# A change to a kernel

A Trainium2 kernel in raw Bass. Each change is traced through the code before it is run; then its result is given, and at the end why.

## The inputs

The reference program's inputs, by name, type and shape:

~~~text
L0_attn_x: float32 [1, 2048, 128]
L0_attn_Wq: float32 [128, 128]
L0_attn_bq: float32 [128]
L0_attn_Wk: float32 [128, 128]
L0_attn_bk: float32 [128]
L0_attn_Wv: float32 [128, 128]
L0_attn_bv: float32 [128]
L0_attn_q_conv: float32 [128, 4]
L0_attn_k_conv: float32 [128, 4]
L0_attn_v_conv: float32 [128, 4]
L0_attn_Wa: float32 [128, 16]
L0_attn_ba: float32 [16]
L0_attn_Wb: float32 [128, 16]
L0_attn_bb: float32 [16]
L0_attn_Wg: float32 [128, 128]
L0_attn_bg: float32 [128]
L0_attn_gn_scale: float32 [128]
L0_attn_gn_bias: float32 [128]
L0_attn_Wo: float32 [128, 128]
L0_attn_bo: float32 [128]
L0_ffn_Wr1: float32 [128, 64]
L0_ffn_br1: float32 [64]
L0_ffn_ln_scale: float32 [64]
L0_ffn_ln_bias: float32 [64]
L0_ffn_Wr2: float32 [64, 8]
L0_ffn_br2: float32 [8]
L0_ffn_W1: float32 [8, 128, 1024]
L0_ffn_b1: float32 [8, 1024]
L0_ffn_W2: float32 [8, 512, 128]
L0_ffn_b2: float32 [8, 128]
L1_attn_ln1_scale: float32 [128]
L1_attn_ln1_bias: float32 [128]
L1_attn_Wq: float32 [128, 16, 8]
L1_attn_bq: float32 [16, 8]
L1_attn_Wk: float32 [128, 16, 8]
L1_attn_bk: float32 [16, 8]
L1_attn_Wv: float32 [128, 16, 8]
L1_attn_bv: float32 [16, 8]
L1_attn_Wo: float32 [16, 8, 128]
L1_attn_bo: float32 [128]
L1_attn_ln2_scale: float32 [128]
L1_attn_ln2_bias: float32 [128]
L1_attn_W1: float32 [128, 512]
L1_attn_b1: float32 [512]
L1_attn_W2: float32 [512, 128]
L1_attn_b2: float32 [128]
L1_ffn_Win: float32 [128, 64]
L1_ffn_bin_: float32 [64]
L1_ffn_W1: float32 [64, 16]
L1_ffn_b1: float32 [64, 16]
L1_ffn_W2: float32 [64, 16]
L1_ffn_b2: float32 [64]
L1_ffn_Wout: float32 [64, 128]
L1_ffn_bout: float32 [128]
L2_attn_wq: float32 [128, 128]
L2_attn_wk: float32 [128, 128]
L2_attn_wv: float32 [128, 128]
L2_attn_wgq: float32 [128, 64]
L2_attn_wgk: float32 [128, 64]
L2_attn_wgv: float32 [128, 64]
L2_attn_r_out_w: float32 [64, 128]
L2_attn_gate_local_w: float32 [16, 8]
L2_attn_gate_remote_w: float32 [16, 8]
L2_attn_w_out: float32 [128, 128]
L2_ffn_W_r: float32 [128, 128]
L2_ffn_W_k: float32 [128, 128]
L2_ffn_W_v: float32 [128, 128]
L2_ffn_mu_r: float32 [128]
L2_ffn_mu_k: float32 [128]
L3_attn_Wq: float32 [128, 1024]
L3_attn_Wkv: float32 [128, 2048]
L3_attn_Wo: float32 [1024, 128]
L3_attn_bo: float32 [128]
L3_ffn_attn_nw: float32 [128]
L3_ffn_attn_nb: float32 [128]
L3_ffn_wg: float32 [128, 8]
L3_ffn_inter_w: float32 [8, 128, 512]
L3_ffn_inter_b: float32 [8, 512]
L3_ffn_output_w: float32 [8, 512, 128]
L3_ffn_output_b: float32 [8, 128]
L3_ffn_res_inter_w: float32 [128, 512]
L3_ffn_res_inter_b: float32 [512]
L3_ffn_res_output_w: float32 [512, 128]
L3_ffn_res_output_b: float32 [128]
L3_ffn_res_coef: float32 [128, 2]
~~~

## The kernel

This version passes the check below. Parts that the changes do not touch are left out, as marked.

~~~python
import math
from contextlib import ExitStack, contextmanager
import concourse.bass as bass
from concourse import mybir
F32 = mybir.dt.float32
ALU = mybir.AluOpType
ACT = mybir.ActivationFunctionType
AX = mybir.AxisListType
ds = bass.ds
P = 128
TOK = 2048
CH = 512
NCH = TOK // CH
NT = TOK // P
# ... lines 15 to 44 left out
    at, n = {}, 0
# ... lines 46 to 48 left out
        at[name] = n
        n += rows
    return at, -(-n // P)
def constants(nc, m, inp, alloc, x_dram):
    at, tiles = row_of_vectors()
    m.at = at
    m.ident = alloc("ident", [P, P])
# ... lines 56 to 63 left out
    m.col = lambda name, i=0, n=P: m.cols[0:n, at[name] + i:at[name] + i + 1]
    with ExitStack() as own:
        rows = own.enter_context(sbuf(nc, "vector_rows", [P, tiles, P]))
        turned = own.enter_context(psum(nc, "vectors_turned", [P, tiles, CH]))
        with stage(nc, "rows_zeroed", "ones_set", "shaped", "rows_loaded", "vectors_turned", "cols_ready",
# ... lines 69 to 71 left out
            def _(pool):
# ... lines 73 to 79 left out
                pool.affine_select(out=m.pick[:].rearrange("p e (h d) -> p e h d", d=HD),
                                   in_=m.pick[:].rearrange("p e (h d) -> p e h d", d=HD),
                                   compare_op=ALU.is_equal, fill=0.0, base=0,
# ... lines 83 to 92 left out
                pool.affine_select(out=m.hdiv[:], in_=m.hdiv[:], compare_op=ALU.is_ge, fill=0.0, base=31,
                                   pattern=[[32, 4]], channel_multiplier=-1).then_inc(shaped, 1)
            def load(eng, names):
                for name in names:
                    tile, r = divmod(at[name], P)
# ... lines 98 to 114 left out
            def _(dve):
# ... lines 116 to 122 left out
                dve.tensor_reduce(m.eye8[:], m.ident[:].rearrange("p (h e) -> p e h", e=HD),
                                  AX.X, ALU.max).then_inc(cols_ready, 1)
            @block.tensor
            def _(pe):
                pe.wait_ge(shaped, 6)
                pe.wait_ge(rows_loaded, 16 * len(VECTORS))
                for t in range(tiles):
                    pe.transpose(turned[:, t, 0:P], rows[:, t, :], m.ident[:]).then_inc(vectors_turned, 1)
def turn_in(nc, m):
    with ExitStack() as own:
        ps = own.enter_context(psum(nc, "x_turned", [P, NCH, CH]))
        with stage(nc, "x_turned", "xT_ready") as (block, x_turned, xT_ready):
            @block.tensor
            def _(pe):
                for n in range(NT):
                    c, k = divmod(n, CH // P)
                    pe.transpose(ps[:, c, k * P:(k + 1) * P], m.xn[:, n * P:(n + 1) * P], m.ident[:]).then_inc(x_turned, 1)
# ... lines 140 to 144 left out
def turn_out(nc, m, out_dram):
    with ExitStack() as own:
        xtm = own.enter_context(sbuf(nc, "y_token_major", [P, NT, P]))
        ps = own.enter_context(psum(nc, "y_turned", [P, NCH, CH]))
        with stage(nc, "y_turned", "y_copied", "y_stored") as (block, y_turned, y_copied, y_stored):
            @block.tensor
            def _(pe):
                for n in range(NT):
                    c, k = divmod(n, CH // P)
                    pe.transpose(ps[:, c, k * P:(k + 1) * P], m.x[:, n * P:(n + 1) * P], m.ident[:]).then_inc(y_turned, 1)
# ... lines 155 to 237 left out
    sb = lambda name, shape: own.enter_context(sbuf(nc, name, shape))
# ... lines 239 to 248 left out
def l0_project(nc, m, r, w):
    with ExitStack() as own:
        sb = lambda name, shape: own.enter_context(sbuf(nc, name, shape))
# ... lines 252 to 255 left out
        ps = own.enter_context(psum(nc, "proj", [P, 2, 4, CH]))
# ... lines 257 to 260 left out
        with stage(nc, "padded", "projected", "biased", "tap", "silued", "squared", "summed", "rooted", "logged",
# ... lines 262 to 299 left out
            def _(act):
                def add_bias(i):
                    for c in range(NCH):
                        act.wait_ge(projected, i * NCH + c + 1)
                        act.activation(raw[:, i % 2, 3 + c * CH:3 + (c + 1) * CH], ps[:, i % 2, c, :], ACT.Identity,
                                       bias=m.col(QKV[i][1])).then_inc(biased, 1)
# ... lines 306 to 329 left out
        with stage(nc, "widened", "bias_turned", "bias_ready", "a_logits", "b_logits", "g_logits", "a_ready", "b_ready", "g_ready", "used") as (
# ... lines 331 to 346 left out
            def _(act):
# ... lines 348 to 353 left out
                for c in range(NCH):
                    act.wait_ge(g_logits, c + 1)
                    act.activation(r.gate[:, cs(c)], ps[:, 0, c, :], ACT.Silu, bias=m.col("L0_attn_bg")).then_inc(g_ready, 1)
# ... lines 357 to 374 left out
        sb = lambda name, shape: own.enter_context(sbuf(nc, name, shape))
# ... lines 376 to 446 left out
def l0_output(nc, m, inp, r):
    with ExitStack() as own:
        sb = lambda name, shape: own.enter_context(sbuf(nc, name, shape))
# ... lines 450 to 453 left out
        ps = own.enter_context(psum(nc, "group_sums", [P, CH]))
        po = own.enter_context(psum(nc, "out_proj", [P, NCH, CH]))
        with stage(nc, "summed", "over_heads", "std_ready", "chain", "gated", "projected", "added") as (
# ... lines 457 to 470 left out
            def _(dve):
# ... lines 472 to 485 left out
                link(dve.tensor_tensor(st[:, 6:7], st[:, 4:5], m.col("L0_attn_gn_scale"), ALU.mult))
                link(dve.tensor_scalar(r.o[:], r.o[:], st[:, 5:6], st[:, 6:7], ALU.add, ALU.mult))
                for c in range(NCH):
                    dve.scalar_tensor_tensor(out=r.o[:, cs(c)], in0=r.o[:, cs(c)], scalar=m.col("L0_attn_gn_bias"),
                                             in1=r.gate[:, cs(c)], op0=ALU.add, op1=ALU.mult).then_inc(gated, 1)
                for c in range(NCH):
                    dve.wait_ge(projected, c + 1)
                    dve.scalar_tensor_tensor(out=m.x[:, cs(c)], in0=po[:, c, :], scalar=m.col("L0_attn_bo"),
# ... lines 494 to 497 left out
def expert_weights(nc, m, h, width, w, bias, k, renormalize, wT, kept=None, post=None):
    SH = [P, NT, EXPERTS]
    SQ = [P, NT, EXPERTS, EXPERTS]
    with ExitStack() as own:
        sb = lambda name, shape: own.enter_context(sbuf(nc, name, shape))
# ... lines 503 to 509 left out
        with stage(nc, "lower_set", "lower_shaped", "logits_ready", "less_max", "exp_ready", "chain", "w_ready", "w_turned", "m_turned",
# ... lines 511 to 514 left out
            def _(pool):
                pool.memset(lower[:], 1.0).then_inc(lower_set, 1)
                pool.wait_ge(lower_set, 1)
                pool.affine_select(out=lower[:], in_=lower[:], compare_op=ALU.is_gt, fill=0.0, base=0,
                                   pattern=[[1, EXPERTS], [-1, EXPERTS]], channel_multiplier=0).then_inc(lower_shaped, 1)
            @block.tensor
            def _(pe):
# ... lines 522 to 527 left out
                for n in range(NT):
                    c, k4 = divmod(n, CH // P)
                    mm = pe.transpose(turned[0:EXPERTS, c, k4 * P:(k4 + 1) * P], p[:, n, :], m.ident[:])
                mm.then_inc(w_turned, 1)
                if kept is not None:
                    pe.wait_ge(w_copied, 1)
                    for n in range(NT):
                        c, k4 = divmod(n, CH // P)
                        mm = pe.transpose(turned[0:EXPERTS, c, k4 * P:(k4 + 1) * P], sel[:, 0, n, :], m.ident[:])
# ... lines 537 to 579 left out
def expert_sum(nc, m, src, w1, w2, halves, b1, b2, wT, scan=None):
    HT = halves * FT
    with ExitStack() as own:
        sb = lambda name, shape: own.enter_context(sbuf(nc, name, shape))
# ... lines 584 to 594 left out
        with stage(nc, "w_loaded0", "w_loaded1", "bias_ready", "up_ready", "activated", "hid_ready",
# ... lines 596 to 623 left out
            def _(pool):
                if scan:
                    pool.wait_ge(z_set, 2)
                def one(e, par, last):
# ... lines 628 to 639 left out
            def _(pe):
# ... lines 641 to 651 left out
                def one(e, par, last):
                    pe.wait_ge(loaded[par], (e - par) * 16 + 32)
                    for c in range(NCH):
# ... lines 655 to 665 left out
                        ahead = scan and not (last and c >= 2)
# ... lines 667 to 678 left out
            def _(act):
                def copy_kq(batch, half, part):
                    act.wait_ge(kq_spread, batch * 4 + part + 1)
                    k = part % 2 * 4
                    act.activation(scan.kq[:, half, part // 2, k:k + 4, :, :].rearrange("p e t j -> p (e t j)"), scan.ps[:],
# ... lines 684 to 687 left out
                def one(e, par, last):
                    act.wait_ge(bias_ready, e + 1)
                    for c in range(NCH):
# ... lines 691 to 705 left out
                        if scan and not (last and c >= 2):
# ... lines 707 to 711 left out
            def _(dve):
                def row(i, e, c):
                    dve.wait_ge(spread, i - 1 if c >= 2 else e * NCH)
                    dve.tensor_scalar(wrow[:, c % 2, :], wT[:, cs(c)], m.ident[0:EXPERTS, ds(e, 1)], None, ALU.mult)\
# ... lines 716 to 737 left out
                if not scan:
                    def plain(e, par, last):
# ... lines 740 to 757 left out
                def one(e, par, last):
# ... lines 759 to 792 left out
def layer0_router(nc, m, inp, wT, loads):
    with ExitStack() as own:
        sb = lambda name, shape: own.enter_context(sbuf(nc, name, shape))
# ... lines 796 to 800 left out
        with psum(nc, "router_up", [R, NCH, CH]) as ps, stage(nc, "up", "biased") as (block, up, biased):
# ... lines 802 to 806 left out
            def _(act):
                for c in range(NCH):
                    act.wait_ge(up, c + 1)
                    act.activation(h[:, cs(c)], ps[:, c, :], ACT.Identity, bias=m.col("L0_ffn_br1", 0, R)).then_inc(biased, 1)
        layernorm(nc, m, h, h, 1e-6, width=R, scale=m.col("L0_ffn_ln_scale", 0, R), bias=m.col("L0_ffn_ln_bias", 0, R),
# ... lines 812 to 815 left out
        sb = lambda name, shape: own.enter_context(sbuf(nc, name, shape))
# ... lines 817 to 839 left out
def layer3_experts(nc, m, inp):
    CAP = max(4, TOK // EXPERTS)
    with ExitStack() as own:
        sb = lambda name, shape: own.enter_context(sbuf(nc, name, shape))
# ... lines 844 to 849 left out
        layernorm(nc, m, m.xn, y, 1e-12, scale=m.col("L3_ffn_attn_nw"), bias=m.col("L3_ffn_attn_nb"),
# ... lines 851 to 853 left out
        with psum(nc, "coef_logits", [P, 2, CH]) as cps, psum(nc, "res_up", [P, 4, CH]) as ups, \
# ... lines 855 to 858 left out
            def _(dve):
# ... lines 860 to 866 left out
                for c in range(NCH):
                    dve.wait_ge(down, c + 1)
                    dve.scalar_tensor_tensor(out=cf[:, 0, cs(c)], in0=yps[:, c % 2, :], scalar=m.col("L3_ffn_res_output_b"),
# ... lines 870 to 892 left out
            def _(act):
# ... lines 894 to 897 left out
                for c in range(NCH):
                    if c >= 2:
                        act.wait_ge(down, c - 1)
                    for f in range(FT):
                        act.wait_ge(up, c * FT + f + 1)
                        act.activation(hid[:, c % 2, f, :], ups[:, f, :], ACT.Gelu_apprx_tanh,
                                       bias=m.col("L3_ffn_res_inter_b", f)).then_inc(hidden, 1)
        expert_sum(nc, m, y, inp["L3_ffn_inter_w"], inp["L3_ffn_output_w"], 1, "L3_ffn_inter_b", "L3_ffn_output_b", wT)
def hidden_mlp(nc, m, src, wa, wb, b1, b2, base):
    with ExitStack() as own:
        hid = own.enter_context(sbuf(nc, "mlp_hidden", [P, 2, FT, CH]))
        ups, yps = own.enter_context(psum(nc, "mlp_up", [P, 4, CH])), own.enter_context(psum(nc, "mlp_down", [P, 2, CH]))
        with stage(nc, "up", "hidden", "down", "based", "added") as (block, up, hidden, down, based, added):
# ... lines 911 to 924 left out
            def _(act):
                for c in range(NCH):
                    if c >= 2:
                        act.wait_ge(down, c - 1)
                    for f in range(FT):
                        act.wait_ge(up, c * FT + f + 1)
                        act.activation(hid[:, c % 2, f, :], ups[:, f, :], ACT.Gelu_apprx_tanh, bias=m.col(b1, f))\
                           .then_inc(hidden, 1)
            @block.gpsimd
            def _(pool):
                for c in range(NCH):
                    pool.tensor_tensor(m.x[:, cs(c)], m.x[:, cs(c)], base[:, cs(c)], ALU.add).then_inc(based, 1)
            @block.vector
            def _(dve):
                for c in range(NCH):
                    dve.wait_ge(down, c + 1)
                    dve.wait_ge(based, c + 1)
                    dve.scalar_tensor_tensor(out=m.x[:, cs(c)], in0=yps[:, c % 2, :], scalar=m.col(b2),
                                             in1=m.x[:, cs(c)], op0=ALU.add, op1=ALU.add).then_inc(added, 1)
def layer1_attention(nc, m, inp):
    KEPS = 1e-3
    with ExitStack() as own:
        sb = lambda name, shape: own.enter_context(sbuf(nc, name, shape))
# ... lines 948 to 955 left out
        layernorm(nc, m, m.xn, y, 1e-6, scale=m.col("L1_attn_ln1_scale"), bias=m.col("L1_attn_ln1_bias"), loads=loads)
# ... lines 957 to 960 left out
        with ExitStack() as inner:
# ... lines 962 to 964 left out
            with stage(nc, "kv_tokens", "q_logits", "kv_raw", "k_ready", "v_ready", "kv_sum", "ones_set", "blocks", "q_ready",
# ... lines 966 to 990 left out
                def _(act):
                    for c in range(NCH):
                        act.wait_ge(q_logits, c + 1)
                        act.activation(q[:, cs(c)], qps[:, c, :], ACT.Relu, bias=m.col("L1_attn_bq")).then_inc(q_biased, 1)
# ... lines 995 to 1016 left out
        with ExitStack() as inner:
# ... lines 1018 to 1020 left out
            with stage(nc, "num_ready", "den_ready", "logged", "inverted", "attn_ready", "projected", "res_ready", "res_biased") as (
# ... lines 1022 to 1047 left out
                def _(dve):
                    def residual(c):
                        dve.wait_ge(projected, c + 1)
                        dve.scalar_tensor_tensor(out=xres[:, cs(c)], in0=ops[:, c % 2, :], scalar=m.col("L1_attn_bo"),
# ... lines 1052 to 1060 left out
        layernorm(nc, m, xres, y, 1e-6, scale=m.col("L1_attn_ln2_scale"), bias=m.col("L1_attn_ln2_bias"),
                  loads=[(wa[:], inp["L1_attn_W1"]), (wb[:], inp["L1_attn_W2"].rearrange("(t p) n -> p t n", p=P))])
        hidden_mlp(nc, m, y, wa, wb, "L1_attn_b1", "L1_attn_b2", xres)
def layer1_ffn(nc, m, inp):
# ... lines 1065 to 1067 left out
    with ExitStack() as own:
        sb = lambda name, shape: own.enter_context(sbuf(nc, name, shape))
# ... lines 1070 to 1078 left out
        with stage(nc, "ones_set", "shaped", "scaled", "units_in", "units_ready", "spread", "hidden", "summed", "biased",
# ... lines 1080 to 1082 left out
            def _(pool):
# ... lines 1084 to 1087 left out
                pool.affine_select(out=v, in_=v, compare_op=ALU.is_equal, fill=0.0, base=0,
                                   pattern=[[-PER, UT], [-1, PER], [0, INNER]], channel_multiplier=1).then_inc(shaped, 1)
                pool.affine_select(out=unit_cols[:], in_=unit_cols[:], compare_op=ALU.is_ge, fill=0.0, base=0,
                                   pattern=[[P, UT], [-INNER, U]], channel_multiplier=1).then_inc(shaped, 1)
                pool.wait_ge(shaped, 2)
                pool.affine_select(out=unit_cols[:], in_=unit_cols[:], compare_op=ALU.is_ge, fill=0.0, base=INNER - 1,
                                   pattern=[[-P, UT], [INNER, U]], channel_multiplier=-1).then_inc(shaped, 1)
            @block.tensor
            def _(pe):
# ... lines 1097 to 1102 left out
                def add_up(k):
                    c, i = divmod(k, UT)
# ... lines 1105 to 1109 left out
                for k in range(NCH * UT):
                    c, i = divmod(k, UT)
# ... lines 1112 to 1124 left out
            def _(act):
                for k in range(NCH * UT):
                    c, i = divmod(k, UT)
# ... lines 1128 to 1130 left out
                    act.activation(hid[:, k % 2, :], hps[:, k % 2, :], ACT.Relu, bias=m.col("L1_ffn_b1", i),
                                   scale=m.col("L1_ffn_W1", i)).then_inc(hidden, 1)
            @block.vector
            def _(dve):
                dve.wait_ge(shaped, 3)
                for i in range(UT):
                    dve.tensor_scalar(unit_cols[:, i, :], unit_cols[:, i, :], m.col("L1_ffn_W2", i), None, ALU.mult)\
                       .then_inc(scaled, 1)
                for c in range(NCH):
                    dve.wait_ge(units_in, c + 1)
                    dve.tensor_scalar(s[:, cs(c)], sps[:, c % 2, :], m.col("L1_ffn_bin_", 0, U), None, ALU.add)\
                       .then_inc(units_ready, 1)
                for c in range(NCH):
                    dve.wait_ge(summed, (c + 1) * UT)
                    dve.tensor_scalar(g[:, cs(c)], gps[:, c % 2, :], m.col("L1_ffn_b2", 0, U), None, ALU.add).then_inc(biased, 1)
                for c in range(NCH):
                    dve.wait_ge(out_ready, c + 1)
                    dve.scalar_tensor_tensor(out=m.x[:, cs(c)], in0=ops[:, c % 2, :], scalar=m.col("L1_ffn_bout"),
                                             in1=m.x[:, cs(c)], op0=ALU.add, op1=ALU.add).then_inc(added, 1)
def layer2_ffn(nc, m, inp):
    with ExitStack() as own:
        sb = lambda name, shape: own.enter_context(sbuf(nc, name, shape))
# ... lines 1153 to 1159 left out
        ps = own.enter_context(psum(nc, "rk", [P, 4, CH]))
        vps = own.enter_context(psum(nc, "v", [P, 2, CH]))
        mus = ("L2_ffn_mu_r", "L2_ffn_mu_k")
        with stage(nc, "w_turned", "w_ready", "om_ready", "zeroed", "prev_ready", "first", "mixed", "r_logits", "k_logits",
# ... lines 1164 to 1167 left out
            def _(pe):
                for i in range(3):
                    pe.transpose(wps[:, i * P:(i + 1) * P], w[:, i, :], m.ident[:]).then_inc(w_turned, 1)
# ... lines 1171 to 1200 left out
            def _(dve):
                dve.wait_ge(w_turned, 3)
                dve.tensor_copy(wt[:].rearrange("p i n -> p (i n)"), wps[:, 0:3 * P]).then_inc(w_ready, 1)
                for i in range(2):
                    dve.tensor_scalar(om[:, i:i + 1], m.col(mus[i]), -1.0, 1.0, ALU.mult, ALU.add).then_inc(om_ready, 1)
# ... lines 1206 to 1208 left out
                for c in range(NCH):
                    for i in range(2):
                        dve.tensor_scalar(mix[:, i, cs(c)], prev[:, cs(c)], om[:, i:i + 1], None, ALU.mult).then_inc(first, 1)
                        dve.wait_ge(first, 2 * c + i + 1)
                        dve.scalar_tensor_tensor(out=mix[:, i, cs(c)], in0=m.xn[:, cs(c)], scalar=m.col(mus[i]),
# ... lines 1214 to 1221 left out
def l2_window(nc, m, inp, r):
    STEPS = TOK // (2 * WIN)
    KW = 2 * WIN
    with ExitStack() as own:
        sb = lambda name, shape: own.enter_context(sbuf(nc, name, shape))
        xpad = sb("x_padded", [P, WIN + TOK])
        kg = sb("k_groups", [P, 4, WIN + TOK])
        mask = sb("window_mask", [P, KW])
# ... lines 1230 to 1244 left out
        with stage(nc, "padded", "k_cut", "masks_set", "vmask_set", "q_masked", "x_copied", "v_raw", "scored",
                      "v_masked", "shifted", "maxed", "less_max", "exped", "totaled", "inverted", "p_ready",
                      "turned", "pt_ready", "out_raw", "out_picked", "local_ready") as (
                block, padded, k_cut, masks_set, vmask_set, q_masked, x_copied, v_raw, scored, v_masked, shifted,
                maxed, less_max, exped, totaled, inverted, p_ready, turned, pt_ready, out_raw, out_picked,
# ... lines 1250 to 1260 left out
            def at(t, s, off):
                return t[:, s * KW + off:s * KW + off + KW] if isinstance(s, int) else t[:, ds(s * KW + off, KW)]
            G8 = [P, 8, KW]
            @block.gpsimd
            def _(pool):
# ... lines 1266 to 1268 left out
                pool.memset(mask[:], 0.0).then_inc(masks_set, 1)
                pool.wait_ge(masks_set, 1)
                for q in range(4):
                    part = mask[q * WIN:(q + 1) * WIN, :]
                    pool.affine_select(out=part, in_=part, compare_op=ALU.is_gt, fill=NEG, base=0,
                                       pattern=[[1, KW]], channel_multiplier=-1).then_inc(masks_set, 1)
                pool.wait_ge(masks_set, 5)
                for q in range(4):
                    part = mask[q * WIN:(q + 1) * WIN, :]
                    pool.affine_select(out=part, in_=part, compare_op=ALU.is_ge, fill=NEG, base=WIN,
                                       pattern=[[-1, KW]], channel_multiplier=1).then_inc(masks_set, 1)
                pool.wait_ge(masks_set, 9)
                for b in range(2):
                    pool.tensor_copy(mask0[:, b, :], mask[:]).then_inc(masks_set, 1)
# ... lines 1283 to 1307 left out
            def _(pe):
# ... lines 1309 to 1326 left out
                def back(s, k):
# ... lines 1328 to 1332 left out
                    for i in range(4):
                        mm = pe.transpose(tps[:, par, i * P:(i + 1) * P],
                                          x[:, k, 2 * i:2 * i + 2, :].rearrange("p g j -> p (g j)"), m.ident[:])
# ... lines 1336 to 1351 left out
            def _(act):
                def exp(s, k):
                    act.wait_ge(less_max, s + 1)
                    act.activation(x[:, k], x[:, k], ACT.Exp).then_inc(exped, 1)
# ... lines 1356 to 1366 left out
            def _(dve):
# ... lines 1368 to 1378 left out
                def front(s, k):
# ... lines 1380 to 1395 left out
                    else:
                        dve.scalar_tensor_tensor(out=x[:, k], in0=sps[:, par, :].rearrange("p (g j) -> p g j", j=KW),
                                                 scalar=HD ** -0.5, in1=mask[:].unsqueeze(1).to_broadcast(G8),
# ... lines 1399 to 1401 left out
                def middle(s, k):
                    dve.wait_ge(exped, s + 1)
# ... lines 1404 to 1427 left out
def l2_latent(nc, m, inp, r):
# ... lines 1429 to 1431 left out
    with ExitStack() as own:
        sb = lambda name, shape: own.enter_context(sbuf(nc, name, shape))
# ... lines 1434 to 1449 left out
        with stage(nc, "mask_set", "pooled", "kv_raw", "blocks", "q_raw", "q_ready", "scored", "shifted", "maxed",
                      "less_max", "exped", "totaled", "inverted", "p_ready", "turned", "pt_ready", "out_raw",
                      "rem_ready") as (
                block, mask_set, pooled, kv_raw, blocks, q_raw, q_ready, scored, shifted, maxed, less_max, exped,
# ... lines 1454 to 1470 left out
            def _(pool):
                pool.memset(lmask[:], 0.0).then_inc(mask_set, 1)
                pool.wait_ge(mask_set, 1)
                for q in range(4):
                    part = lmask[q * 32:(q + 1) * 32]
                    pool.affine_select(out=part, in_=part, compare_op=ALU.is_ge, fill=NEG, base=q,
# ... lines 1477 to 1483 left out
            def _(pe):
# ... lines 1485 to 1499 left out
                def body(n, k):
# ... lines 1501 to 1509 left out
                    for i in range(4):
                        mm = pe.transpose(tps[:, par, i * P:(i + 1) * P],
                                          x[:, k, 2 * i:2 * i + 2, :].rearrange("p g j -> p (g j)"), m.ident[:])
# ... lines 1513 to 1523 left out
            def _(act):
# ... lines 1525 to 1529 left out
                def exp(n, k):
                    act.wait_ge(less_max, n + 1)
                    act.activation(x[:, k], x[:, k], ACT.Exp).then_inc(exped, 1)
# ... lines 1533 to 1548 left out
            def _(dve):
# ... lines 1550 to 1562 left out
                for i in range(4):
                    for half in range(2):
                        h = 2 * i + half
                        rows = slice(half * 64, half * 64 + 64)
# ... lines 1567 to 1580 left out
                def middle(n, k):
                    dve.wait_ge(exped, n + 1)
# ... lines 1583 to 1601 left out
def layer2_attention(nc, m, inp):
    with ExitStack() as own:
        sb = lambda name, shape: own.enter_context(sbuf(nc, name, shape))
# ... lines 1605 to 1611 left out
        with ExitStack() as inner:
            r.k = inner.enter_context(sbuf(nc, "l2_k", [P, TOK]))
            with psum(nc, "qk_proj", [P, 2, NCH, CH]) as ps, stage(nc, "q_raw", "k_raw", "q_ready", "k_ready", "gates") as (
# ... lines 1615 to 1626 left out
                def _(dve):
                    for i, name in enumerate(("L2_attn_gate_local_w", "L2_attn_gate_remote_w")):
                        dve.tensor_scalar(gate_w[:, i, :], m.head_ones[:], m.col(name), None, ALU.mult).then_inc(gates, 1)
# ... lines 1630 to 1682 left out
F16 = mybir.dt.float16
def weave(a, b, early=0.0):
    out, i = [], 0
    for j, y in enumerate(b):
        while i < len(a) and i * len(b) <= (j + early) * len(a):
            out.append(a[i])
            i += 1
        out.append(y)
    return out + a[i:]
def layer3_attention(nc, m, inp):
# ... lines 1693 to 1698 stand in the diff
    ORDER = [NT - 1 - p // 2 if p % 2 == 0 else p // 2 for p in range(NT)]
    BLOCKS = NT + 1
    hi = slice(DH, P)
    UNITS = [("q", c) for c in range(NCH)] + [("k", c) for c in range(NCH)] + [("v", i) for i in range(2)]
    UNIT_AT = {(0, 0): 0, (1, 0): 1, (1, 1): 2, (2, 0): 3, (3, 0): 4, (3, 1): 5, (4, 0): 6, (5, 0): 7, (5, 1): 8, (6, 0): 9}
    UBANK, OBANK = 6, 7
    RING = 3
    slots, slot_of = [None], {}
    for p in range(2, NT + 2):
        for half in (1, 0):
            slot_of[p, half] = len(slots)
            slots.append((p, half))
    assert len(slots) % RING == 0
    for p in range(2):
        for half in (1, 0):
            slot_of[p, half] = slot_of[NT + p, half] - len(slots)
    def banks(p, half):
        s = slot_of[p, half] % RING
        return slice(2 * s, 2 * s + 2)
    exps_of = lambda p: (1, 0) if ORDER[p] >= NT // 2 else (0,)
    exps_before = lambda p: sum(len(exps_of(x)) for x in range(p))
    NEXP = exps_before(NT)
    exps_by = lambda p, half: exps_before(p) + exps_of(p).index(half) + 1
    def place(p):
        t = ORDER[p]
        return p // 2 % 2, (0 if p % 2 == 0 else ORDER[p - 1] + 1), t + 1
    held_by = lambda p: (p - 4, p - 3) if p in (0, 2) else (p - 4,)
    def wait(eng, sem, value):
        if not isinstance(value, int) or value > 0:
            eng.wait_ge(sem, value)
    def heads(eng, prologue, head, epilogue):
        prologue(lambda per_head, k, ahead=0: per_head * (ahead - 1) + k)
        def pair(i, first, last):
            for par in range(2):
                head(lambda per_head, k, ahead=0: i * (2 * per_head) + (par + ahead) * per_head + k,
                     par, i * 2 + par, first and par == 0, last and par == 1)
# ... lines 1735 to 1744 left out
    def shift(at, par, p, n=NT):
        d = p // n
        return (lambda per_head, k, ahead=0: at(per_head, k, ahead + d)), (par if d == 0 else 1 - par), p % n
    with ExitStack() as own:
        sb = lambda name, shape, dt=F32: own.enter_context(nc.sbuf_tensor(f"{name}_{nc.next_id()}", shape, dt))
        o_all = sb("o_all", [P, NT, H * DH])
        with ExitStack() as inner:
            sb = lambda name, shape, dt=F32: inner.enter_context(nc.sbuf_tensor(f"{name}_{nc.next_id()}", shape, dt))
            wq, wk, wv = sb("w_q2", [P, 2, DH]), sb("w_k2", [P, 2, DH]), sb("w_v", [P, DH])
            qs2, kh2, kl2 = (sb(n, [P, 2, TOK], F16) for n in ("q_pair", "k_high", "k_low"))
            v2 = sb("v_pair", [P, 2, NT, VW], F16)
# ... lines 1756 to 1762 stand in the diff
            ps = inner.enter_context(psum(nc, "scores", [P, 8, CH]))
            flat = lambda x: x.rearrange("p b c -> p (b c)")
            o_pair = ps[:, OBANK, :].rearrange("p (r c) -> p r c", r=2)
            with stage(nc, "w_loaded", "const_set", "q_raw", "k_raw", "v_raw", "q_high", "q_low", "k_highs",
                       "k_lows", "v_high", "v_low", "scored", "half_maxed", "biased", "exped", "masked",
                       "p_high", "p_low", "hT0", "hT1", "hT2", "hT3", "lT0", "lT1", "lT2", "lT3",
                       "summed", "o_out", "den_set", "den_inverted", "o_summed", "o_ready") as (
                    block, w_loaded, const_set, q_raw, k_raw, v_raw, q_high, q_low, k_highs, k_lows, v_high, v_low,
                    scored, half_maxed, biased, exped, masked, p_high, p_low,
# ... lines 1772 to 1775 left out
                def turned_before(eng, turned, at, p):
                    for before in held_by(p):
                        now, _, b = shift(at, 0, before)
                        wait(eng, turned[b % 4], now(16 * PER_SLOT, turns_by(b)))
                @block.sync
                def _(sp):
# ... lines 1782 to 1786 left out
                    def turn_high(at, p):
                        buf, b0, n = place(p)
                        wait(sp, p_high, at(NT, p + 1))
                        wait(sp, summed, at(PAIRS, p // 2 + 1 - 2))
                        sp.dma_start_transpose(pTh[:, buf, b0:b0 + n, :], flat(ph[:, buf, b0:b0 + n, :]))\
                          .then_inc(high_turned[p % 4], 16)
                    def turn_low(at, p):
                        buf, b0, n = place(p)
                        wait(sp, p_low, at(NT, p + 1))
                        sp.dma_start_transpose(pTl[:, buf, b0:b0 + n, :], flat(pl[:, buf, b0:b0 + n, :]))\
# ... lines 1797 to 1801 left out
                    def head(at, par, h, first, last):
                        for p in range(NT):
                            if not first or p >= 1:
                                turn_low(*shift(at, par, p - 1)[::2])
# ... lines 1806 to 1809 left out
                    def epilogue(at):
                        turn_low(*shift(at, 0, -1)[::2])
                    heads_in_line(prologue, head, epilogue)
                @block.gpsimd
                def _(pool):
                    def finish(at, par, h, piece):
                        n = slice(piece * NT // 2, (piece + 1) * NT // 2)
                        if piece == 0:
                            wait(pool, o_out, at(PAIRS, PAIRS))
                        part = lambda a: raw[:, par, n, a:a + DH]
                        pool.tensor_tensor(part(0), part(0), part(DH), ALU.add).then_inc(o_summed, 1)
                        wait(pool, o_summed, at(2, piece + 1))
                        wait(pool, den_inverted, at(1, 1))
# ... lines 1823 to 1833 stand in the diff
                        turned_before(pool, low_turned, at, p)
# ... lines 1835 to 1849 stand in the diff
                                before, before_par, _ = shift(at, par, -1)
                                finish(before, before_par, h - 1, (p - 8) // 2)
                    def epilogue(at):
                        low(*shift(at, 0, -1)[::2])
                        for piece in range(2):
                            finish(shift(at, 0, -1)[0], 1, H - 1, piece)
                    heads(pool, prologue, head, epilogue)
                @block.tensor
                def _(pe):
                    def free(at, p, half, first):
                        slot, ahead = slot_of[p, half] - RING, 0
# ... lines 1861 to 1866 left out
                        p, half = slots[slot]
                        if first and ahead and p < NT:
                            return
                        now, _, p = shift(at, 0, p)
                        wait(pe, half_maxed, now(2 * NT, 2 * p + 2 - half, ahead))
                        if half in exps_of(p):
                            wait(pe, exped, now(NEXP, exps_by(p, half), ahead))
                    def unit_free(at, u):
# ... lines 1875 to 1879 left out
                        wait(pe, done, at(each, k + 1, ahead))
                    def project(at, u, b):
                        kind, c = UNITS[u]
                        if u == 0:
                            wait(pe, w_loaded, at(80, 80, 1))
# ... lines 1885 to 1892 left out
                                      start=True, stop=True).then_inc(done, 1)
                    def scores(at, par, p, half):
                        b = banks(p, half)
                        now, par, p = shift(at, par, p)
                        if p == 0 and half == 1:
                            wait(pe, q_low, now(NCH, NCH))
                            wait(pe, k_lows, now(NCH, NCH))
                        q = qs2[:, par, ORDER[p] * P:(ORDER[p] + 1) * P]
                        for k, start in ((kh2, True), (kl2, False)):
# ... lines 1902 to 1907 stand in the diff
                        work = products(pair)
                        mine = work[piece * len(work) // pieces:(piece + 1) * len(work) // pieces]
                        for p, part, b in mine:
                            buf, b0, n = place(p)
                            if b == 0:
                                wait(pe, (high_turned, low_turned)[part][p % 4], at(16 * PER_SLOT, turns_by(p)))
                            if (p, part, b) == work[0]:
                                wait(pe, o_out, at(PAIRS, pair))
                                if pair == 0:
                                    wait(pe, v_low, at(2, 2))
                            mm = pe.matmul(o_pair[:, p % 2, 0:VW], (pTh, pTl)[part][:, buf, b0 + b, :], v2[:, par, b, :],
                                           start=(part == 0 and b == 0), stop=(part == 1 and b == n - 1))
# ... lines 1920 to 1925 stand in the diff
                                    if not (last and s == PAIRS - 1):
                                        free(at, 2 * s + 2 + i, half, first)
                                        scores(at, par, 2 * s + 2 + i, half)
# ... lines 1929 to 1934 stand in the diff
                    def prologue(at):
                        for u in range(len(UNITS)):
                            if u >= 2:
                                pe.wait_ge(q_low, min(u - 1, NCH))
                                if u - 1 > NCH:
                                    pe.wait_ge(k_lows, u - 1 - NCH)
                            project(at, u, UBANK + u % 2)
# ... lines 1942 to 1947 stand in the diff
                        for pair in range(-LAG, 0):
                            now, v_par, k = shift(at, 0, pair, PAIRS)
                            add_up(now, v_par, k, 0, 1)
                    heads(pe, prologue, head, epilogue)
                @block.scalar
                def _(act):
                    def high(at, par, u, b):
                        kind, c = UNITS[u]
                        if kind == "q":
                            wait(act, q_raw, at(NCH, c + 1, 1))
                            act.activation(qs2[:, par, cs(c)], ps[:, b, :], ACT.Copy, scale=SCALE).then_inc(q_high, 1)
                        elif kind == "k":
                            wait(act, k_raw, at(NCH, c + 1, 1))
                            act.activation(kh2[:, par, cs(c)], ps[:, b, :], ACT.Copy).then_inc(k_highs, 1)
                        else:
                            wait(act, v_raw, at(2, c + 1, 1))
                            act.activation(v2[:, par, 8 * c:8 * c + 8, 0:DH],
                                           ps[:, b, :].rearrange("p (n d) -> p n d", d=DH), ACT.Copy).then_inc(v_high, 1)
# ... lines 1966 to 1971 stand in the diff
                            act.activation(flat(p32[:, buf, b0 + first:b0 + first + w, :]),
                                           flat(ps[:, banks(p, half), :])[:, 0:w * P], ACT.Exp,
# ... lines 1974 to 1980 stand in the diff
                    def out(at, par, pair):
                        wait(act, summed, at(PAIRS, pair + 1))
                        if pair == 0:
                            wait(act, o_ready, at(2, -2))
                        act.activation(raw[:, par, 2 * pair:2 * pair + 2, :], o_pair[:, :, 0:VW], ACT.Copy).then_inc(o_out, 1)
                    def head(at, par, h, first, last):
                        for s in range(PAIRS):
                            exp(at, 2 * s)
                            if not first or s > LAG:
                                out(*shift(at, par, s - LAG - 1, PAIRS))
                            for i in range(2):
                                if i:
                                    exp(at, 2 * s + 1)
                                if not first or s + i:
                                    split(*shift(at, par, 2 * s + i - 1)[::2])
                                if (s, i) in UNIT_AT and not last:
# ... lines 1997 to 2000 left out
                    def epilogue(at):
                        split(*shift(at, 0, -1)[::2])
                        for pair in range(-LAG - 1, 0):
                            out(*shift(at, 0, pair, PAIRS))
                    heads(act, prologue, head, epilogue)
                @block.vector
                def _(dve):
                    def low(at, par, u, b):
                        kind, c = UNITS[u]
                        if kind == "q":
                            wait(dve, q_high, at(NCH, c + 1, 1))
# ... lines 2012 to 2014 left out
                        elif kind == "k":
                            wait(dve, k_highs, at(NCH, c + 1, 1))
                            dve.tensor_tensor(kl2[:, par, cs(c)], ps[:, b, :], kh2[:, par, cs(c)], ALU.subtract)\
                               .then_inc(k_lows, 1)
                        else:
                            wait(dve, v_high, at(2, c + 1, 1))
# ... lines 2021 to 2023 left out
                    def maxima(at, p):
                        b = [banks(p, half) for half in range(2)]
                        now, _, p = shift(at, 0, p)
                        for half in (1, 0):
                            wait(dve, scored, now(2 * NT, 2 * p + 2 - half))
                            dve.tensor_reduce(mx[:, p % 2, half:half + 1], flat(ps[:, b[half], :]), AX.X, ALU.max, negate=True)\
                               .then_inc(half_maxed, 1)
                        wait(dve, half_maxed, now(2 * NT, 2 * p + 2))
                        wait(dve, exped, now(NEXP, exps_before(p + 1), -1))
                        dve.tensor_scalar(bias[:, p:p + 1], mx[:, p % 2, 0:1], mx[:, p % 2, 1:2], math.log(LIFT),
                                          ALU.min, ALU.add).then_inc(biased, 1)
                    def denominators(at, par):
                        wait(dve, o_out, at(PAIRS, PAIRS))
                        dve.tensor_scalar(den[:, par, 0, :], raw[:, par, :, 2 * DH], EPS * LIFT, None, ALU.add)\
                           .then_inc(den_set, 1)
                        wait(dve, den_set, at(1, 1))
                        dve.reciprocal(den[:, par, 1, :], den[:, par, 0, :]).then_inc(den_inverted, 1)
                    def head(at, par, h, first, last):
                        for s in range(PAIRS):
                            for i in range(2):
                                if not (last and s == PAIRS - 1):
                                    maxima(at, 2 * s + 2 + i)
                                if (s, i) in UNIT_AT and not last:
                                    low(at, 1 - par, UNIT_AT[s, i], UBANK)
                            if s == 3 and not first:
                                denominators(*shift(at, par, -1)[:2])
# ... lines 2050 to 2054 left out
                    def epilogue(at):
                        denominators(shift(at, 0, -1)[0], 1)
# ... lines 2057 to 2063 left out
        with stage(nc, "turned", "copied", "projected", "added") as (block, turned, copied, projected, added):
            @block.tensor
            def _(pe):
                def project(i):
                    c, k = divmod(i, KT)
                    pe.wait_ge(copied, i + 1)
                    pe.matmul(ops[:, c, :], wo[:, k, :], oT[:, i % 2, :], start=(k == 0), stop=(k == KT - 1)).then_inc(projected, 1)
                for i in range(NCH * KT):
                    c, k = divmod(i, KT)
                    if i >= 2:
                        pe.wait_ge(copied, i - 1)
                    for n in range(4):
                        mm = pe.transpose(tps[:, i % 2, n * P:(n + 1) * P], o_all[:, ORDER.index(4 * c + n), k * P:(k + 1) * P], m.ident[:])
# ... lines 2077 to 2088 left out
            def _(dve):
                for c in range(NCH):
                    dve.wait_ge(projected, (c + 1) * KT)
                    dve.scalar_tensor_tensor(out=m.x[:, cs(c)], in0=ops[:, c, :], scalar=m.col("L3_attn_bo"),
# ... lines 2093 to 2124 left out
~~~

## The check

Each version is built for the chip and then run in the instruction-level simulator with its race detector on. The run must end, and the outputs must be finite and agree with the reference within bounds. A version can fail by a data race, a semaphore race, a deadlock, NaN or inf, wrong values, a read of memory that it has not written, or a refusal by the build. The simulator fills memory that was never written with NaN and refuses most reads of bytes that still belong to an earlier tile.

## Change 1, to the kernel above

~~~diff
--- before.py
+++ after.py
@@ -1693,6 +1693,7 @@
     H, DH = 16, 64
     SCALE, EPS = DH ** -0.5, 1e-8
     LIFT = 2.0 ** 14
+    FUTURE = -60000.0
     VW = 2 * DH + 1
     PAIRS = NT // 2
     LAG = 2
@@ -1756,7 +1757,7 @@
             p32 = sb("p", [P, 2, BLOCKS, P])
             ph, pl = sb("p_high", [P, 2, BLOCKS, P], F16), sb("p_low", [P, 2, BLOCKS, P], F16)
             pTh, pTl = sb("pT_high", [P, 2, BLOCKS, P], F16), sb("pT_low", [P, 2, BLOCKS, P], F16)
-            tri = sb("past", [P, P])
+            tri, ident16 = sb("future", [P, P], F16), sb("ident_half", [P, P], F16)
             mx, bias = sb("half_max", [P, 2, 2]), sb("exp_bias", [P, NT])
             raw = sb("o_raw", [P, 2, NT, VW])
             den = sb("den", [P, 2, 2, NT])
@@ -1823,11 +1824,6 @@
                         pool.tensor_tensor(o_all[:, n, ds(h * DH, DH)], part(0),
                                            den[:, par, 1, n].unsqueeze(2).to_broadcast([P, NT // 2, DH]), ALU.mult)\
                             .then_inc(o_ready, 1)
-                    def mask(at, p):
-                        buf, b0, n = place(p)
-                        wait(pool, exped, at(NEXP, exps_before(p + 1)))
-                        diag = p32[:, buf, b0 + n - 1, :]
-                        pool.tensor_tensor(diag, diag, tri[:], ALU.mult).then_inc(masked, 1)
                     def low(at, p):
                         buf, b0, n = place(p)
                         wait(pool, p_high, at(NT, p + 1))
@@ -1835,15 +1831,14 @@
                         pool.tensor_tensor(flat(pl[:, buf, b0:b0 + n, :]), flat(p32[:, buf, b0:b0 + n, :]),
                                            flat(ph[:, buf, b0:b0 + n, :]), ALU.subtract).then_inc(p_low, 1)
                     def prologue(at):
-                        pool.memset(tri[:], 1.0).then_inc(const_set, 1)
+                        pool.memset(tri[:], 0.0).then_inc(const_set, 1)
                         pool.memset(v2[:, :, :, 2 * DH:VW], 1.0).then_inc(const_set, 1)
-                        pool.wait_ge(const_set, 2)
-                        pool.affine_select(out=tri[:], in_=tri[:], compare_op=ALU.is_ge, fill=0.0, base=0,
+                        pool.tensor_copy(ident16[:], m.ident[:]).then_inc(const_set, 1)
+                        pool.wait_ge(const_set, 3)
+                        pool.affine_select(out=tri[:], in_=tri[:], compare_op=ALU.is_ge, fill=FUTURE, base=0,
                                            pattern=[[-1, P]], channel_multiplier=1).then_inc(const_set, 1)
-                        pool.wait_ge(const_set, 3)
                     def head(at, par, h, first, last):
                         for p in range(NT):
-                            mask(at, p)
                             if not first or p >= 1:
                                 low(*shift(at, par, p - 1)[::2])
                             if not first and p in (8, 10):
@@ -1902,6 +1897,12 @@
                             for i in range(2):
                                 mm = pe.matmul(ps[:, b.start + i, :], q, k[:, par, cs(2 * half + i)], start=start, stop=not start)
                         mm.then_inc(scored, 1)
+                    def mask(at, p):
+                        half, col = divmod(ORDER[p % NT], NT // 2)
+                        diag = flat(ps[:, banks(p, half), :])[:, col * P:(col + 1) * P]
+                        now, _, p = shift(at, 0, p)
+                        wait(pe, half_maxed, now(2 * NT, 2 * p + 2 - half))
+                        pe.matmul(diag, ident16[:], tri[:], start=False, stop=True, skip_group_check=True).then_inc(masked, 1)
                     def products(pair):
                         return [(p, part, b) for p in (2 * pair, 2 * pair + 1) for part in range(2) for b in range(ORDER[p] + 1)]
                     def add_up(at, par, pair, piece, pieces):
@@ -1920,6 +1921,7 @@
                         if piece == pieces - 1:
                             mm.then_inc(summed, 1)
                     def head(at, par, h, first, last):
+                        mask(at, 1)
                         for s in range(PAIRS):
                             for i in range(2):
                                 for half in (1, 0):
@@ -1929,6 +1931,10 @@
                                     if half == 1 and (s, i) in UNIT_AT and not last:
                                         unit_free(at, UNIT_AT[s, i])
                                         project(at, UNIT_AT[s, i], UBANK)
+                                    if (i, half) == (0, 0) and s:
+                                        mask(at, 2 * s + 1)
+                                    if (i, half) == (1, 1) and not (last and s == PAIRS - 1):
+                                        mask(at, 2 * s + 2)
                                     if (i, half) != (0, 1) and (not first or s >= LAG):
                                         now, v_par, pair = shift(at, par, s - LAG, PAIRS)
                                         add_up(now, v_par, pair, 2 * i + 1 - half - 1, 3)
@@ -1942,6 +1948,8 @@
                         for p in range(2):
                             for half in (1, 0):
                                 if (p, half) == (1, 0):
+                                    pe.wait_ge(const_set, 4)
+                                    mask(at, NT)
                                     free(shift(at, 0, NT)[0], p, half, False)
                                 scores(at, 1, NT + p, half)
                     def epilogue(at):
@@ -1966,6 +1974,7 @@
                     def exp(at, p):
                         buf, b0, n = place(p)
                         wait(act, biased, at(NT, p + 1))
+                        wait(act, masked, at(NT, p + 1))
                         wait(act, p_low, at(NT, held_by(p)[-1] + 1))
                         for half in exps_of(p):
                             first, w = 8 * half, min(n - 8 * half, 8)
@@ -1974,7 +1983,7 @@
                                            bias=bias[:, p:p + 1]).then_inc(exped, 1)
                     def split(at, p):
                         buf, b0, n = place(p)
-                        wait(act, masked, at(NT, p + 1))
+                        wait(act, exped, at(NEXP, exps_before(p + 1)))
                         turned_before(act, high_turned, at, p)
                         act.activation(flat(ph[:, buf, b0:b0 + n, :]), flat(p32[:, buf, b0:b0 + n, :]), ACT.Copy)\
                            .then_inc(p_high, 1)
~~~

### Trace

1. The diff in order:
 - `FUTURE = -60000.0` is added.
 - `tri` becomes F16 and `ident16` is new.
 - The pool's `mask` goes, and with it `wait(pool, exped, ...)`.
 - The pool prologue sets `tri` to 0, fills the future with FUTURE, and casts `m.ident`. `const_set` now reaches 4, and the pool's last wait on it goes.
 - PE gains `mask`, a matmul onto the diagonal block of `ps`, incrementing `masked`.
 - PE `head` calls mask for 1, 2s+1 and 2s+2. The prologue calls `mask(at, NT)` after `const_set` 4.
 - ACT `exp` also waits on `masked`. `split` waits on `exped` instead.

2. Space and operands. `tri` was 512 B per partition; two F16 tiles take 256 + 256 = 512 B, so there is no growth. The matmul reads F16 from SBUF and writes 128 fp32 columns to PSUM. The pool touches SBUF only. In fp16, 60000 = 1875 × 32, so FUTURE is exact and below 65504. `m.ident` belongs to an earlier stage.

3. Values. The output is `ident16.T @ tri`, that is `tri[i,j]`. The affine value is i − j: where it is at least 0 the 0 stays, otherwise −60000 is written. Queries sit on partitions (q is stationary) and keys on columns, so keys after the query get −60000. Exp of about −60000 plus bias underflows to 0, as the multiply gave before. Kept entries get an exact zero added.

4. Diagonal address. Even p has ORDER 15 − p/2, from 15 to 8, so half 1. Odd p has ORDER 0 to 7, so half 0. At p=0, col 7 is flat columns 896:1024, the end of the slot's second bank. At p=15, ORDER 7 gives half 0, col 7. At p=2, ORDER 14 gives half 1, col 6. Keys in half h start at h·1024, matching `cs(2 * half + i)`. No block of 128 crosses a 512-column bank.

5. Does `start=False` add, or overwrite? The Trainium skill's PSUM page says a matmul without `first_mm` adds where `has_written` is set, and a `first_mm` matmul in that bank and quadrant clears the bits. `scores` starts each bank once with kh2, covering 512 columns, then adds kl2. DVE reads leave the bits alone. The next `start=True` in that slot comes with the next scores there. The mask therefore adds, provided it precedes that reuse.

6. Slots. (p,1) has slot 2p−3 and (p,0) has slot 2p−2 for p≥2; the length is 33. The early ones are (0,1)=−4, (0,0)=−3, (1,1)=−2, (1,0)=−1, with modulo-3 positions 2, 0, 1, 2. (16,1)=29 and (17,0)=32 are also at position 2, so `banks(NT, ...)` and `banks(1, ...)` agree across heads.
 - Prologue: scores (0,1), (0,0), (1,1), then mask 0, then `free` for (1,0), which takes position 2 from (0,1). The mask is before the overwrite.
 - s=0: mask 1 on position 2, before (2,0) takes it. (2,1) takes position 1, (3,1) position 0, then mask 2 on slot 1; (3,0), slot 4, follows.
 - s=1: (4,1) slot 5, (4,0) slot 6, mask 3 on slot 4; (5,1), slot 7, then reuses it. Mask 4 on slot 5 comes before (5,0), slot 8.
 - s=7: mask 15 on (15,0), slot 28, before (17,1), slot 31. Mask 16 on slot 29, before (17,0), slot 32.
 Every mask hits live scores.

7. Does PE block on an exp whose mask it has not issued? `free` for (1,0) needs exped of (0,1), hence masked 1: issued just before. (2,0) needs exped (1,0), hence masked 2: mask 1 opens the head. (3,0) needs exped (2,1), masked 3: mask 2 precedes. Generally, (2s+2,1) takes slot 4s−2, (2s,0), covered by mask 2s in the trip before. (2s+2,0) takes (2s+1,1), which odd p never exponentiates, so only half_maxed counts. (2s+3,1) takes (2s+1,0), covered by mask 2s+1 just before. (2s+3,0) takes (2s+2,1), covered by mask 2s+2. Slot 0 is None; its handling in `free` is left out, but its predecessor (0,0) needs only mask 0. No cycle here.

8. Can the new half_maxed waits close a cycle through the projection units? Mask 2s+1 needs `maxima(2s+1)`, which DVE runs after `low` of the (s−1,0) unit. That needs ACT `high`, after exp 2s−2 and split 2s−3; mask 2s−2 was issued in trip s−2. Mask 2s+2 needs maxima of (2s+2,1), after the (s−1,1) unit, whose ACT `high` follows exp 2s−1; mask 2s−1 is at (s−1,0). ACT runs exp 2s+1 before split 2s, and only add_up of pair s−2 is asked of PE in trip s, so its newest row is 2s−3. No backward edge appears. In the prologue, mask needs half_maxed 1; all units are projected and (0,1) is scored.

9. Counts of `masked`. The prologue gives 1. A non-last head adds p=1, 2, then 3..16: 16 increments. The total before head h's `mask(at, 1)` is 16h+1. `exp(at, p)` waits 16h+p+1, exactly mask p. For mask 16, `shift` gives p=0 and ahead 1, so the half_maxed value is 32(h+1)+1. In the prologue `per_head*(1-1)+1` = 1. In the last head mask 16 is skipped but mask 15 remains: 256 in all, the last value ACT needs.

10. Bank conflicts. The DVE read of a masked half is finished, since mask waits 2p+2−half. ACT reads row p after `masked` p+1. Overwriting waits for exped. The other half lies in another slot's banks. The bias still uses unmasked maxima, as before. The PE→PE writes to one bank here all have operands on 128 partitions, so one row tile, and are in program order, which the PSUM page states for MATMULs.

11. Lost waits of the removed pool mask. `split` now waits `exps_before(p+1)`, every exp of p, before reading p32. Pool `low` reads p32 after `p_high`, which follows that wait. Reuse of p32 waits p_low. Could v2's ones column be read unordered? It was reached through the pool mask; now PE waits const_set 4 itself, with its memset among the four increments. The pool's wait for 3 needs all three earlier ones, so neither wait can be met by a substitute. `tri` and `ident16` are covered by the same 4.

12. Weighing. The riskiest access is the mask's late accumulation between DVE's read and ACT's read of the same bank. It closes through `wait(pe, half_maxed, ...)` and `wait(act, masked, at(NT, p + 1))`. A small remainder lies with the builder's acceptance of fp16 `affine_select`, and with a matmul onto a closed group, for which `skip_group_check=True` is given. The forecast is that the version passes.

Verdict before the run: it passes the check (chance of passing: 88 in 100).

### Result

The version passed the check. It also gave the right result on a Trainium2 chip.

## Why change 1 passed

A near version deadlocked:

~~~text
DeadlockException: Deadlock detected!
simulate(): machine quiescent with 33 timeline(s) still parked — deadlock:
  core 0 I-10160: parked on SemWait { wait: SyncWait { sync_type: semaphore, id: 114, ant_name: Some("exped_8208"), wait_mode: sem_ge_imm, wait_value: Some(3), wait_reg: None }, receive_overhead_ns: 29 }
  core 0 I-13830: parked on SemWait { wait: SyncWait { sync_type: semaphore, id: 115, ant_name: Some("masked_8209"), wait_mode: sem_ge_imm, wait_value: Some(2), wait_reg: None }, receive_overhead_ns: 8 }
[cut]
~~~

From that version to this one:

~~~diff
--- before.py
+++ after.py
@@ -1922,4 +1922,5 @@
                             mm.then_inc(summed, 1)
                     def head(at, par, h, first, last):
+                        mask(at, 1)
                         for s in range(PAIRS):
                             for i in range(2):
@@ -1931,5 +1932,5 @@
                                         unit_free(at, UNIT_AT[s, i])
                                         project(at, UNIT_AT[s, i], UBANK)
-                                    if (i, half) == (0, 0):
+                                    if (i, half) == (0, 0) and s:
                                         mask(at, 2 * s + 1)
                                     if (i, half) == (1, 1) and not (last and s == PAIRS - 1):
~~~

The tightest place is the start of a head. `slot_of` gives (1,0) slot −1 and (2,0) slot 2, so `free(at, 2, 0, first)` waits for the exp of row 1. `exps_before(1)` is 2, because row 0 has two exps, so the value in the first head is `exped` ≥ 3. `exp(at, 1)` waits for `masked` ≥ 2, and `mask` now issues from the tensor queue itself. Mask 1 must therefore stand ahead of that `free`; the line `mask(at, 1)` before the loop puts it there. It waits only for `half_maxed` 4, which needs both halves of row 1 scored, done in the prologue.

The near version issued mask 1 at `(i, half) == (0, 0)`, after the `free` and scores of (2,0). Its message shows one instruction parked on `exped_8208` at 3 (I-10160, likely the tensor engine's `free`) and one on `masked_8209` at 2 (I-13830, likely `exp(at, 1)`). Each needs the other. In later trips mask 2s+1 may follow (2s+2,0): that tile reuses the slot of (2s+1,1), which has no exp.

The rule comes from the code: an in-order queue must issue an increment before its own wait that depends on it. The message confirms it.

The trace in hindsight. The forecast was right. Step 7 decided it: "(2,0) needs exped (1,0), hence masked 2: mask 1 opens the head" is the edge the near version broke. Recounted: 33 slots, 16 `masked` increments in each head but the last, 256 in all. Step 12 ranked the accumulation between two readers as riskiest, while the near run points to the order in step 7. The pass settles the builder's acceptance of the fp16 `affine_select`, and the matmul onto a closed group with `skip_group_check=True`. Step 7 left the slot 0 branch of `free` to unprinted lines, and step 8 leaned on the vector engine's unprinted prologue.

To carry over. When a step moves onto an engine that also waits for that step's consumers, check at the first trip of the ring, where slot numbering may differ from the steady pattern, that its issue precedes every such wait on the same queue.
